# A change to a kernel

A Trainium2 kernel in raw Bass. Each change is traced through the code before it is run; then its result is given, and at the end why.

## The inputs

The reference program's inputs, by name, type and shape:

~~~text
x: float32 [32, 64, 128]
ctx_1024: float32 [32, 64, 128]
mask_1x1xSxS2_bk0: bool [1, 1, 64, 64]
L0_attn_W_Q: float32 [128, 128]
L0_attn_W_K: float32 [128, 128]
L0_attn_W_V: float32 [128, 128]
L0_attn_W_O: float32 [128, 128]
L0_xattn_Wq: float32 [128, 128]
L0_xattn_bq: float32 [128]
L0_xattn_Wk: float32 [128, 128]
L0_xattn_bk: float32 [128]
L0_xattn_Wv: float32 [128, 128]
L0_xattn_bv: float32 [128]
L0_xattn_Wo: float32 [128, 128]
L0_xattn_bo: float32 [128]
L0_ffn_W_in: float32 [2040, 128]
L0_ffn_b_in: float32 [2040]
L0_ffn_W_out: float32 [128, 2040]
~~~

## The kernel

This version passes the check below.

~~~python
from contextlib import ExitStack
import numpy as np
import concourse.bass as bass
from concourse import mybir
F32 = mybir.dt.float32
F32R = mybir.dt.float32r
BF16 = mybir.dt.bfloat16
U8 = mybir.dt.uint8
ACT = mybir.ActivationFunctionType
ALU = mybir.AluOpType
AX_X = mybir.AxisListType.X
P = 128
D = 128
H = 16
HD = D // H
S = 64
B = 32
QUADS = B // 4
GROUPS = 4
TREES = 8
NODES = 255
INNER = 127
UNITS = 2 * TREES
CHUNKS = 4
CT = B * S // CHUNKS
BY_DVE = (13, 15)
SPLIT = 3
EPS = 1e-5
NEG = -1e30
def build(nc, io):
    with ExitStack() as ctx:
        def sb(name, shape, dt=F32):
            return ctx.enter_context(nc.sbuf_tensor(name, shape, dt))
        def bank(name):
            return ctx.enter_context(nc.psum_tensor(name, [P, 512], F32))
        def sem(name):
            return ctx.enter_context(nc.semaphore(name))
        x = sb("x", [P, QUADS, 2, D])
        ident = sb("ident", [P, P])
        ident16 = sb("ident16", [P, P], BF16)
        twice16 = sb("twice16", [P, P], BF16)
        w_qk = sb("w_qk", [P, 2, 2 * D])
        w_v = sb("w_v", [P, 2, 2, D // 2])
        w_o = sb("w_o", [P, 2, D])
        b_qk = sb("b_qk", [P, 2 * D])
        b_v = sb("b_v", [P, D])
        b_o = sb("b_o", [P, D])
        rope_cos = sb("rope_cos", [P, 2, 2, 2 * D])
        rope_sin = sb("rope_sin", [P, 2, 2, 2 * D])
        causal = sb("causal", [P, S], BF16)
        bias_a = sb("bias_a", [P, H, S], BF16)
        bias_b = sb("bias_b", [P, H, S], BF16)
        mask32 = sb("mask32", [P, S // 4], mybir.dt.int32)
        w_in = sb("w_in", [P, TREES * NODES])
        w_out = sb("w_out", [P, UNITS, D])
        b_in = sb("b_in", [P, UNITS])
        ancestor = sb("ancestor", [P, NODES], BF16)
        wanted = sb("wanted", [P, 2])
        head_mask = sb("head_mask", [P, 4])
        half = sb("half", [P, 4])
        stats = sb("stats", [P, 4, 6])
        mean_var = sb("mean_var", [P, 4, 2])
        var_eps = sb("var_eps", [P, 4])
        rstd = sb("rstd", [P, 4])
        carrier = sb("carrier", [P, 1])
        prime = sb("prime", [P, 2])
        silu_first = sb("silu_first", [P, 1])
        warm = sb("warm", [P, 512], BF16)
        xn = sb("xn", [P, 2, 2, D])
        ctx_in = sb("ctx_in", [P, 2, 2, D])
        xT = sb("xT", [P, 2, 4 * D])
        qk = sb("qk", [P, 2, 2, 2 * D])
        rot_a = sb("rot_a", [P, 2, 2 * D])
        rot_b = sb("rot_b", [P, 2, 2 * D])
        qk_rot = sb("qk_rot", [P, 2, 2, 2 * D])
        kT = sb("kT", [P, 2, 4, 2, P])
        qT = sb("qT", [P, 2, 2, P])
        v_blk = sb("v_blk", [P, 2, 4, H // 2, 2, HD + 1])
        row_max = sb("row_max", [P, GROUPS, 8])
        shifted = sb("shifted", [P, GROUPS, 512])
        prob = sb("prob", [P, GROUPS, 512])
        inv_sum = sb("inv_sum", [P, 2 * H])
        o = sb("o", [P, 2, D])
        oT = sb("oT", [P, 2, P])
        xn_f = sb("xn_f", [P, 4, D])
        xf_h = sb("xf_h", [P, CHUNKS, CT], F32R)
        xf_l = sb("xf_l", [P, CHUNKS, CT], F32R)
        w_in_h = sb("w_in_h", [P, TREES * NODES], F32R)
        w_in_l = sb("w_in_l", [P, TREES * NODES], F32R)
        w_out_h = sb("w_out_h", [P, UNITS, D], F32R)
        w_out_l = sb("w_out_l", [P, UNITS, D], F32R)
        act_r = sb("act_r", [P, 8, CT])
        dec_r = sb("dec_r", [P, 4, CT], BF16)
        pick_r = sb("pick_r", [P, 4, CT])
        pick_h = sb("pick_h", [P, 4, CT], F32R)
        pick_l = sb("pick_l", [P, 4, CT], F32R)
        yT = sb("yT", [P, CT])
        score_bank = [bank(f"score{j}") for j in range(GROUPS)]
        turn_bank = [bank(f"turn{j}") for j in range(2)]
        misc_bank = bank("misc")
        pv_bank = bank("pv")
        x_in = [sem("x_in0"), sem("x_in1")]
        const_in = [sem(f"const_in{i}") for i in range(5)]
        ctx_got = [sem("ctx_got0"), sem("ctx_got1")]
        out_done = sem("out_done")
        stats_part = sem("stats_part")
        mean_done = sem("mean_done")
        eps_added = sem("eps_added")
        xn_done = sem("xn_done")
        bo_added = sem("bo_added")
        v_init = sem("v_init")
        mask_done = sem("mask_done")
        qk_got = sem("qk_got")
        v_got = sem("v_got")
        max_done = sem("max_done")
        shift_done = sem("shift_done")
        inv_done = sem("inv_done")
        o_done = sem("o_done")
        x_new = sem("x_new")
        pool_init = sem("pool_init")
        rstd_done = sem("rstd_done")
        rot_done = sem("rot_done")
        rope_done = sem("rope_done")
        first_rope = sem("first_rope")
        warm_init = sem("warm_init")
        xT_ready = sem("xT_ready")
        qk_ready = sem("qk_ready")
        v_ready = sem("v_ready")
        kq_ready = sem("kq_ready")
        score_ready = sem("score_ready")
        turn_ready = sem("turn_ready")
        pv_ready = sem("pv_ready")
        oT_ready = sem("oT_ready")
        proj_ready = sem("proj_ready")
        xT_got = sem("xT_got")
        kq_got = sem("kq_got")
        exp_done = sem("exp_done")
        oT_got = sem("oT_got")
        f_xT_ready = sem("f_xT_ready")
        f_xh_done = sem("f_xh_done")
        f_xl_done = sem("f_xl_done")
        w_high = sem("w_high")
        w_low = sem("w_low")
        logit_ready = sem("logit_ready")
        act_done = sem("act_done")
        dec_done = sem("dec_done")
        count_ready = sem("count_ready")
        picked = sem("picked")
        pick_high = sem("pick_high")
        pick_low = sem("pick_low")
        pick_low_dve = sem("pick_low_dve")
        y_ready = sem("y_ready")
        yT_got = sem("yT_got")
        y_turned = sem("y_turned")
        block = ctx.enter_context(nc.Block())
        def at_least(n, least):
            return not isinstance(n, int) or n >= least
        def unit(c, u):
            return c * UNITS + u
        def rows(u):
            return INNER if u % 2 == 0 else P
        @block.sync
        def _(sp):
            x_view = io["x"].rearrange("(n t p) d -> p n t d", p=P, t=2)
            ctx_view = io["ctx"].rearrange("(n t p) d -> n p t d", p=P, t=2)
            sp.dma_start(x[:, 0:2], x_view[:, 0:2]).then_inc(x_in[0], 16)
            sp.dma_start(ident[:, :], io["ident"]).then_inc(const_in[0], 16)
            sp.dma_start(w_qk[:, :, :], io["w_qk"]).then_inc(const_in[0], 16)
            for t in range(2):
                sp.dma_start(rope_cos[:, :, t, :], io["cos"]).then_inc(const_in[1], 16)
                sp.dma_start(rope_sin[:, :, t, :], io["sin"]).then_inc(const_in[1], 16)
            sp.dma_start(w_v[:, :, :, :], io["w_v"]).then_inc(const_in[2], 16)
            sp.dma_start(head_mask[:, :], io["head_mask"]).then_inc(const_in[2], 16)
            sp.dma_start(ident16[:, :], io["ident16"]).then_inc(const_in[2], 16)
            sp.dma_start(causal[:, :], io["causal"]).then_inc(const_in[2], 16)
            sp.dma_start(w_o[:, :, :], io["w_o"]).then_inc(const_in[2], 16)
            sp.dma_start(x[:, 2:QUADS], x_view[:, 2:QUADS]).then_inc(x_in[1], 16)
            sp.dma_start(mask32[S:P, :], io["mask"]).then_inc(const_in[3], 16)
            sp.dma_start(twice16[:, :], io["twice16"]).then_inc(const_in[3], 16)
            sp.dma_start(bias_a[:, :, :], io["bias_a"]).then_inc(const_in[3], 16)
            sp.dma_start(bias_b[0:S, :, :], io["bias_b"]).then_inc(const_in[3], 16)
            sp.dma_start(b_qk[:, :], io["b_qk"].partition_broadcast(P)).then_inc(const_in[3], 16)
            sp.dma_start(b_v[:, :], io["b_v"].partition_broadcast(P)).then_inc(const_in[3], 16)
            sp.dma_start(b_o[:, :], io["b_o"].partition_broadcast(P)).then_inc(const_in[3], 16)
            sp.dma_start(w_in[:, :], io["w_in"]).then_inc(const_in[4], 16)
            sp.dma_start(w_out[:, :, :], io["w_out"]).then_inc(const_in[4], 16)
            sp.dma_start(b_in[:, :], io["b_in"]).then_inc(const_in[4], 16)
            sp.dma_start(ancestor[0:INNER, :], io["ancestor"]).then_inc(const_in[4], 16)
            sp.dma_start(wanted[:, :], io["wanted"]).then_inc(const_in[4], 16)
            with sp.Fori(0, QUADS // 2) as half_q:
                for p in range(2):
                    q = half_q * 2 + p
                    sp.wait_ge(xT_ready, q + QUADS - 1)
                    sp.dma_start(ctx_in[:, p], ctx_view[q]).then_inc(ctx_got[p], 16)
            out_view = io["out"].rearrange("(c t p) d -> c p t d", p=P, t=4)
            xc = x[:, :, :, :].rearrange("p (c a) t d -> p c (a t) d", a=2)
            with sp.Fori(0, CHUNKS) as c:
                sp.wait_ge(x_new, c + 2 * QUADS + 2)
                sp.dma_start(out_view[c], xc[:, c]).then_inc(out_done, 16)
            sp.wait_ge(out_done, 16 * CHUNKS)
        @block.tensor
        def _(pe):
            mm = nc.tensor.matmul
            def turn_kq(n, p):
                if at_least(n, 1):
                    pe.wait_ge(rope_done, n + 1)
                else:
                    pe.wait_ge(first_rope, 1)
                pe.wait_ge(v_got, n + 1)
                for half_, c0 in enumerate((D, 0)):
                    for t in range(2):
                        c = (2 * half_ + t) * P
                        last = nc.tensor.transpose(misc_bank[:, c:c + P], qk_rot[:, p, t, c0:c0 + D], ident[:, :])
                last.then_inc(kq_ready, 1)
            def turn_x(n, p, cross, bank=misc_bank):
                pe.wait_ge(xn_done, n + 1)
                if at_least(n, 2):
                    pe.wait_ge(kq_got, n)
                for t in range(2):
                    last = nc.tensor.transpose(bank[:, t * P:(t + 1) * P], xn[:, p, t, :], ident[:, :])
                if cross:
                    pe.wait_ge(ctx_got[p], n * 8 - 8 * (QUADS + p) + 16)
                    for t in range(2):
                        last = nc.tensor.transpose(bank[:, (2 + t) * P:(3 + t) * P],
                                                   ctx_in[:, p, t, :], ident[:, :])
                last.then_inc(xT_ready, 1)
            def project_qk(n, p, cross, bank=misc_bank):
                pe.wait_ge(xT_got, n + 1)
                for t in range(2):
                    at = bank[:, t * 2 * D:(t + 1) * 2 * D]
                    if cross:
                        mm(at[:, 0:D], xT[:, p, t * P:(t + 1) * P], w_qk[:, 1, 0:D], start=True, stop=True)
                        last = mm(at[:, D:2 * D], xT[:, p, (2 + t) * P:(3 + t) * P], w_qk[:, 1, D:2 * D],
                                  start=True, stop=True)
                    else:
                        last = mm(at, xT[:, p, t * P:(t + 1) * P], w_qk[:, 0, :], start=True, stop=True)
                last.then_inc(qk_ready, 1)
            def project_v(n, p, cross, bank=misc_bank):
                pe.wait_ge(qk_got, n + 1)
                for b in range(4):
                    c = (2 * P if cross else 0) + b * S
                    for a in range(2):
                        last = mm(bank[S * a:S * a + S, b * S:(b + 1) * S], xT[:, p, c:c + S],
                                  w_v[:, int(cross), a, :], start=True, stop=True)
                last.then_inc(v_ready, 1)
            def biases(cross, groups):
                for j in groups:
                    out = score_bank[j]
                    if cross:
                        both = out[:, :].rearrange("p (t i k) -> p t i k", t=2, i=4)
                        for k, table in enumerate((bias_a, bias_b)):
                            bias = table[:, 4 * j:4 * j + 4, :].unsqueeze(1).to_broadcast([P, 2, 4, S])
                            mm(both, twice16[:, :], bias, start=(k == 0), stop=False, skip_group_check=True)
                    else:
                        mm(out[:, :].rearrange("p (a k) -> p a k", k=S), ident16[:, :],
                           causal[:, :].unsqueeze(1).to_broadcast([P, 8, S]), start=True, stop=False,
                           skip_group_check=True)
            def scores(n, p, groups):
                if groups[0] == 0:
                    pe.wait_ge(kq_got, n + 1)
                for t in range(2):
                    for j in groups:
                        r = slice(32 * j, 32 * j + 32)
                        for b in range(2):
                            last = mm(score_bank[j][S * b:S * b + S, t * 256:(t + 1) * 256],
                                      qT[r, p, t, S * b:S * b + S], kT[r, p, :, t, S * b:S * b + S],
                                      start=False, stop=True, skip_group_check=True)
                        if t == 1:
                            last.then_inc(score_ready, 1)
            def turn_scores(s, j):
                pe.wait_ge(shift_done, s * 4 + j + 1)
                if j >= 2:
                    pe.wait_ge(exp_done, s * 4 + j - 1)
                for c in range(4):
                    last = nc.tensor.transpose(turn_bank[j % 2][:, c * P:(c + 1) * P],
                                               shifted[:, j, c * P:(c + 1) * P], ident[:, :])
                last.then_inc(turn_ready, 1)
            def attend(s, p, j):
                pe.wait_ge(exp_done, s * 4 + j + 1)
                if j == 0:
                    pe.wait_ge(x_new, s + 1)
                for t in range(2):
                    for m in range(2):
                        pair = 2 * j + m
                        c = (t * 8 + pair) * 2 * (HD + 1)
                        for b in range(2):
                            q0 = (2 * t + m) * P + S * b
                            last = mm(pv_bank[S * b:S * b + S, c:c + 2 * (HD + 1)], prob[:, j, q0:q0 + S],
                                      v_blk[:, p, 2 * t + b, pair, :, :].rearrange("p a e -> p (a e)"), start=True, stop=True)
                if j == 3:
                    last.then_inc(pv_ready, 1)
            def turn_o(s):
                pe.wait_ge(o_done, s + 1)
                for t in range(2):
                    last = nc.tensor.transpose(pv_bank[:, t * P:(t + 1) * P], o[:, t, :], ident[:, :])
                last.then_inc(oT_ready, 1)
            def project_o(s, cross):
                pe.wait_ge(oT_got, s + 1)
                for t in range(2):
                    last = mm(pv_bank[:, t * D:(t + 1) * D], oT[:, t, :], w_o[:, int(cross), :],
                              start=True, stop=True)
                last.then_inc(proj_ready, 1)
            def step(s, p, c0, c1, c2):
                attends, scoring, projects = c0 is not None, c1 is not None, c2 is not None
                if attends:
                    turn_scores(s, 0)
                    turn_scores(s, 1)
                if scoring:
                    turn_kq(s + 1, 1 - p)
                if attends:
                    attend(s, p, 0)
                    for j in range(2, 4):
                        turn_scores(s, j)
                        attend(s, p, j - 1)
                if scoring:
                    biases(c1, (0,))
                if attends:
                    attend(s, p, 3)
                if projects:
                    turn_x(s + 2, p, c2)
                if scoring:
                    biases(c1, (1, 2) if c1 else (1, 2))
                if projects:
                    project_qk(s + 2, p, c2)
                if scoring:
                    scores(s + 1, 1 - p, (0, 1))
                if attends:
                    turn_o(s)
                if scoring:
                    biases(c1, (3,))
                if projects:
                    project_v(s + 2, p, c2)
                if attends:
                    project_o(s, c0)
                if scoring:
                    scores(s + 1, 1 - p, (2, 3))
            def f_turn_x(c):
                pe.wait_ge(xn_done, c + 2 * QUADS + 1)
                if isinstance(c, int):
                    pe.wait_ge(kq_got, 2 * QUADS)
                for t in range(4):
                    last = nc.tensor.transpose(misc_bank[:, t * P:(t + 1) * P], xn_f[:, t, :], ident[:, :])
                last.then_inc(f_xT_ready, 1)
            def logits(c, u):
                if u >= 2 or at_least(c, 1):
                    pe.wait_ge(act_done, unit(c, u - 1))
                r, n0 = rows(u), (u % UNITS // 2) * NODES + (u % 2) * INNER
                for k, (w, v) in enumerate(((w_in_h, xf_h), (w_in_h, xf_l), (w_in_l, xf_h))):
                    last = mm(score_bank[u % 2][0:r, :], w[:, n0:n0 + r], v[:, c + u // UNITS, :], start=(k == 0), stop=(k == 2))
                last.then_inc(logit_ready, 1)
            count_bank = [score_bank[2], score_bank[3], turn_bank[0], turn_bank[1]]
            def counts(c, u):
                pe.wait_ge(dec_done, c * TREES + u // 2 + 1)
                r, n0 = rows(u), (u % 2) * INNER
                mm(count_bank[u % 4][0:r, :], ancestor[0:INNER, n0:n0 + r], dec_r[0:INNER, (u // 2) % 4, :],
                   start=True, stop=True).then_inc(count_ready, 1)
            def out_product(c, u):
                if isinstance(c, int) and c == CHUNKS - 1 and u in BY_DVE:
                    pe.wait_ge(pick_low_dve, BY_DVE.index(u) + 1)
                elif isinstance(c, int) and c == CHUNKS - 1:
                    pe.wait_ge(pick_low, unit(c, u + 1) - sum(v < u for v in BY_DVE))
                else:
                    pe.wait_ge(pick_low, unit(c, u + 1))
                if u == 0 and isinstance(c, int) and c == 0:
                    pe.wait_ge(x_new, 2 * QUADS + 1)
                elif u == 0:
                    pe.wait_ge(yT_got, c)
                r = rows(u)
                parts = ((w_out_h, pick_h), (w_out_h, pick_l), (w_out_l, pick_h))
                for k, (w, v) in enumerate(parts):
                    last = mm(pv_bank[:, :], w[0:r, u, :], v[0:r, u % 4, :], start=(u == 0 and k == 0),
                              stop=(u == UNITS - 1 and k == 2))
                if u == UNITS - 1:
                    last.then_inc(y_ready, 1)
            def turn_y(c):
                pe.wait_ge(yT_got, c + 1)
                for t in range(4):
                    last = nc.tensor.transpose(misc_bank[:, t * P:(t + 1) * P], yT[:, t * P:(t + 1) * P], ident[:, :])
                last.then_inc(y_turned, 1)
            def beat(c, u, more):
                if u + 2 < UNITS or more:
                    counts(c, u + 2)
                if u == UNITS - 4 and more:
                    pe.wait_ge(f_xl_done, c + 2)
                if u + 4 < UNITS or more:
                    logits(c, u + 4)
                if u == 9 and more:
                    pe.wait_ge(x_new, c + 2 * QUADS + 1)
                    f_turn_x(c + 1)
                if u >= 1:
                    out_product(c, u - 1)
                elif at_least(c, 1):
                    out_product(c - 1, UNITS - 1)
            def first_beats(c):
                for u in range(SPLIT):
                    beat(c, u, True)
            def raise_clock(products):
                for k in range(products):
                    mm(pv_bank[:, :], warm[:, 0:P], warm[:, :], start=True, stop=True)
            pe.wait_ge(warm_init, 1)
            raise_clock(11)
            pe.wait_ge(const_in[0], 32)
            turn_x(0, 0, False)
            project_qk(0, 0, False)
            turn_x(1, 1, False, turn_bank[0])
            project_qk(1, 1, False, turn_bank[0])
            pe.wait_ge(const_in[2], 80)
            project_v(0, 0, False)
            biases(False, (0, 1))
            turn_kq(0, 0)
            project_v(1, 1, False, turn_bank[0])
            raise_clock(4)
            scores(0, 0, (0, 1))
            biases(False, (2, 3))
            raise_clock(2)
            scores(0, 0, (2, 3))
            pe.wait_ge(v_got, 2)
            with pe.Fori(0, QUADS // 2 - 1) as pair:
                for p in range(2):
                    step(pair * 2 + p, p, False, False, False)
            step(QUADS - 2, 0, False, False, True)
            pe.wait_ge(const_in[3], 112)
            pe.wait_ge(mask_done, 1)
            step(QUADS - 1, 1, False, True, True)
            with pe.Fori(QUADS // 2, QUADS - 1) as pair:
                for p in range(2):
                    step(pair * 2 + p, p, True, True, True)
            step(2 * QUADS - 2, 0, True, True, None)
            f_turn_x(0)
            last_q = 2 * QUADS - 1
            turn_scores(last_q, 0)
            turn_scores(last_q, 1)
            attend(last_q, 1, 0)
            turn_scores(last_q, 2)
            attend(last_q, 1, 1)
            turn_scores(last_q, 3)
            attend(last_q, 1, 2)
            pe.wait_ge(w_low, 2)
            pe.wait_ge(f_xl_done, 1)
            logits(0, 0)
            attend(last_q, 1, 3)
            logits(0, 1)
            pe.wait_ge(const_in[4], 80)
            counts(0, 0)
            counts(0, 1)
            turn_o(last_q)
            logits(0, 2)
            logits(0, 3)
            project_o(last_q, True)
            first_beats(0)
            with pe.Fori(0, CHUNKS - 1) as c:
                for u in range(SPLIT, UNITS):
                    beat(c, u, True)
                first_beats(c + 1)
                turn_y(c)
            for u in range(SPLIT, UNITS):
                beat(CHUNKS - 1, u, False)
            out_product(CHUNKS - 1, UNITS - 1)
            turn_y(CHUNKS - 1)
        @block.scalar
        def _(act):
            copy = nc.scalar.copy
            def exps(s, j):
                act.wait_ge(turn_ready, s * 4 + j + 1)
                nc.scalar.activation(prob[:, j, :], turn_bank[j % 2][:, :], ACT.Exp).then_inc(exp_done, 1)
            def get_k(p, i):
                nc.scalar.activation(kT[:, p, i].rearrange("p t k -> p (t k)"), misc_bank[:, 0:2 * P],
                                     ACT.Copy, scale=head_mask[:, i:i + 1])
            def get_q(p):
                copy(qT[:, p, :, :].rearrange("p t k -> p (t k)"), misc_bank[:, 2 * P:4 * P]).then_inc(kq_got, 1)
            def get_xT(n, p, cross, bank=misc_bank):
                act.wait_ge(xT_ready, n + 1)
                w = 4 * P if cross else 2 * P
                copy(xT[:, p, 0:w], bank[:, 0:w]).then_inc(xT_got, 1)
            def get_oT(s):
                act.wait_ge(oT_ready, s + 1)
                copy(oT[:, :, :].rearrange("p t k -> p (t k)"), pv_bank[:, 0:2 * P]).then_inc(oT_got, 1)
            def step(s, p, c0, c1, c2, spare=None):
                attends, scoring, projects = c0 is not None, c1 is not None, c2 is not None
                if attends:
                    exps(s, 0)
                    exps(s, 1)
                if scoring:
                    act.wait_ge(kq_ready, s + 2)
                    get_k(1 - p, 0)
                    get_k(1 - p, 1)
                if attends:
                    exps(s, 2)
                if scoring:
                    get_k(1 - p, 2)
                    get_k(1 - p, 3)
                if attends:
                    exps(s, 3)
                if scoring:
                    get_q(1 - p)
                if projects:
                    get_xT(s + 2, p, c2)
                if spare is not None:
                    spare()
                if attends:
                    get_oT(s)
            get_xT(0, 0, False)
            get_xT(1, 1, False, turn_bank[0])
            act.wait_ge(const_in[2], 80)
            act.wait_ge(kq_ready, 1)
            for i in range(GROUPS):
                get_k(0, i)
            get_q(0)
            with act.Fori(0, QUADS // 2 - 1) as pair:
                for p in range(2):
                    step(pair * 2 + p, p, False, False, False)
            act.wait_ge(const_in[4], 80)
            step(QUADS - 2, 0, False, False, True,
                 spare=lambda: copy(w_in_h[:, :], w_in[:, :]).then_inc(w_high, 1))
            step(QUADS - 1, 1, False, True, True,
                 spare=lambda: copy(w_out_h[:, :, :], w_out[:, :, :]).then_inc(w_high, 1))
            with act.Fori(QUADS // 2, QUADS - 1) as pair:
                for p in range(2):
                    step(pair * 2 + p, p, True, True, True)
            def f_x(c):
                act.wait_ge(f_xT_ready, c + 1)
                copy(xf_h[:, c, :], misc_bank[:, :]).then_inc(f_xh_done, 1)
            def silu(c, u):
                r, v = rows(u), u % UNITS
                act.wait_ge(logit_ready, unit(c, u + 1))
                if isinstance(c, int) and (c, u) == (0, 0):
                    act.wait_ge(dec_done, 1)
                nc.scalar.activation(act_r[0:r, u % 8, :], score_bank[u % 2][0:r, :], ACT.Silu,
                                     bias=b_in[0:r, v:v + 1]).then_inc(act_done, 1)
            def high(c, u):
                act.wait_ge(picked, unit(c, u + 1))
                copy(pick_h[0:rows(u), u % 4, :], pick_r[0:rows(u), u % 4, :]).then_inc(pick_high, 1)
            def beat(c, u, more):
                if u == 10 and more:
                    f_x(c + 1)
                if u + 4 < UNITS or more:
                    silu(c, u + 4)
                if u == 0 and at_least(c, 1):
                    get_y(c - 1)
                if u + 2 < UNITS or more:
                    high(c, u + 2)
            def get_y(c):
                act.wait_ge(y_ready, c + 1)
                copy(yT[:, :], pv_bank[:, :]).then_inc(yT_got, 1)
            step(2 * QUADS - 2, 0, True, True, None)
            f_x(0)
            for j in range(GROUPS):
                exps(2 * QUADS - 1, j)
            act.wait_ge(pool_init, 1)
            nc.scalar.activation(silu_first[:, :], half[:, 0:1], ACT.Silu)
            silu(0, 0)
            silu(0, 1)
            silu(0, 2)
            get_oT(2 * QUADS - 1)
            high(0, 0)
            silu(0, 3)
            high(0, 1)
            for u in range(SPLIT):
                beat(0, u, True)
            with act.Fori(0, CHUNKS - 1) as c:
                for u in range(SPLIT, UNITS):
                    beat(c, u, True)
                for u in range(SPLIT):
                    beat(c + 1, u, True)
            for u in range(SPLIT, UNITS):
                beat(CHUNKS - 1, u, False)
            get_y(CHUNKS - 1)
        @block.vector
        def _(dve):
            tt, ts = nc.vector.tensor_tensor, nc.vector.tensor_scalar
            def moments(n, tiles):
                tile_stats(tiles)
                all_stats(n, len(tiles))
            def tile_stats(tiles):
                for t, tile in enumerate(tiles):
                    last = nc.vector.bn_stats(stats[:, t, :], tile)
                last.then_inc(stats_part, 1)
            def all_stats(n, k):
                if at_least(n, 1):
                    dve.wait_ge(xn_done, n)
                dve.wait_ge(stats_part, n + 1)
                nc.vector.memset(carrier[:, :], 0.0)
                for t in range(k):
                    last = nc.vector.bn_aggr(mean_var[:, t, :], stats[:, t, :])
                last.then_inc(mean_done, 1)
                dve.wait_ge(mean_done, n + 1)
                ts(var_eps[:, 0:k], mean_var[:, 0:k, 1], EPS, None, ALU.add).then_inc(eps_added, 1)
            def norm(n, tiles, outs):
                dve.wait_ge(rstd_done, n + 1)
                scale(tiles, outs, range(len(tiles))).then_inc(xn_done, 1)
            def scale(tiles, outs, some):
                for t in some:
                    last = ts(outs[t], tiles[t], mean_var[:, t, 0:1], rstd[:, t:t + 1], ALU.subtract, ALU.mult)
                return last
            def norm_quad(n, p, cross):
                q = n - QUADS if cross else n
                tiles = [x[:, q, t, :] for t in range(2)]
                moments(n, tiles)
                if at_least(n, 2):
                    dve.wait_ge(xT_ready, n - 1)
                norm(n, tiles, [xn[:, p, t, :] for t in range(2)])
                if cross:
                    dve.wait_ge(xn_done, n + 1)
                    tt(x[:, q], x[:, q], b_o[:, :].unsqueeze(1).to_broadcast([P, 2, D]), ALU.add).then_inc(bo_added, 1)
            def get_qk(n, p, cross, bank=misc_bank):
                dve.wait_ge(qk_ready, n + 1)
                if at_least(n, 2):
                    dve.wait_ge(rope_done, n - 1)
                got = bank[:, :].rearrange("p (t c) -> p t c", t=2)
                if cross:
                    last = tt(qk[:, p], got, b_qk[:, :].unsqueeze(1).to_broadcast([P, 2, 2 * D]), ALU.add)
                else:
                    last = nc.vector.tensor_copy(qk[:, p], got)
                last.then_inc(qk_got, 1)
            def get_v(n, p, cross, bank=misc_bank):
                dve.wait_ge(v_ready, n + 1)
                got = bank[:, 0:4 * S].rearrange("p (b h e) -> p b h e", b=4, e=HD)
                bias = b_v[:, :].rearrange("p (h a e) -> p h a e", a=2, e=HD)
                for a in range(2):
                    r = slice(S * a, S * a + S)
                    to, src = v_blk[r, p, :, :, a, 0:HD], got[r]
                    if cross:
                        last = tt(to, src, bias[r, :, a, :].unsqueeze(1).to_broadcast([S, 4, H // 2, HD]), ALU.add)
                    else:
                        last = nc.vector.tensor_copy(to, src)
                last.then_inc(v_got, 1)
            def shift(n, j):
                dve.wait_ge(score_ready, n * 4 + j + 1)
                if at_least(n, 1):
                    dve.wait_ge(shift_done, n * 4 + j - 3)
                got = score_bank[j][:, :].rearrange("p (a k) -> p a k", k=S)
                nc.vector.reduce_max(row_max[:, j, :], got, AX_X).then_inc(max_done, 1)
                dve.wait_ge(max_done, n * 4 + j + 1)
                tt(shifted[:, j, :].rearrange("p (a k) -> p a k", k=S), got,
                   row_max[:, j, :].unsqueeze(2).to_broadcast([P, 8, S]), ALU.subtract).then_inc(shift_done, 1)
            def normalise(s):
                dve.wait_ge(pv_ready, s + 1)
                dve.wait_ge(x_new, s + 1)
                got = pv_bank[:, 0:2 * H * (HD + 1)].rearrange("p (a e) -> p a e", e=HD + 1)
                nc.vector.reciprocal(inv_sum[:, :].unsqueeze(2), got[:, :, HD:HD + 1]).then_inc(inv_done, 1)
                dve.wait_ge(inv_done, s + 1)
                tt(o[:, :, :].rearrange("p t (h e) -> p (t h) e", e=HD), got[:, :, 0:HD],
                   inv_sum[:, :].unsqueeze(2).to_broadcast([P, 2 * H, HD]), ALU.mult).then_inc(o_done, 1)
            def residual(s, cross):
                q = s - QUADS if cross else s
                dve.wait_ge(proj_ready, s + 1)
                if cross:
                    dve.wait_ge(bo_added, q + 1)
                at = x[:, q].rearrange("p t d -> p (t d)")
                tt(at, pv_bank[:, 0:2 * D], at, ALU.add).then_inc(x_new, 1)
            def rope_first():
                dve.wait_ge(const_in[1], 64)
                dve.wait_ge(qk_ready, 1)
                got = misc_bank[:, :]
                cos = rope_cos[:, 0].rearrange("p t c -> p (t c)")
                sin = rope_sin[:, 0].rearrange("p t c -> p (t c)")
                ra = rot_a[:, :, :].rearrange("p t c -> p (t c)")
                rb = rot_b[:, :, :].rearrange("p t c -> p (t c)")
                def pairs(v):
                    return v.rearrange("p (h a) -> p h a", a=2)
                tt(ra, got, cos, ALU.mult)
                tt(pairs(rb), pairs(got)[:, :, ::-1], pairs(sin), ALU.mult).then_inc(qk_got, 1)
                dve.wait_ge(qk_got, 1)
                tt(qk_rot[:, 0].rearrange("p t c -> p (t c)"), ra, rb, ALU.add).then_inc(first_rope, 1)
            def step(s, p, c0, c1, c2):
                attends, scoring, projects = c0 is not None, c1 is not None, c2 is not None
                if projects:
                    norm_quad(s + 2, p, c2)
                if attends:
                    normalise(s)
                if projects:
                    get_qk(s + 2, p, c2)
                if scoring:
                    shift(s + 1, 0)
                    shift(s + 1, 1)
                if projects:
                    get_v(s + 2, p, c2)
                if attends:
                    residual(s, c0)
                if scoring:
                    shift(s + 1, 2)
                    shift(s + 1, 3)
            nc.vector.memset(warm[:, :], 0.0).then_inc(warm_init, 1)
            nc.vector.memset(v_blk[:, :, :, :, :, :].rearrange("p a b h c e -> p (a b h c e)"), 0.0).then_inc(v_init, 1)
            nc.vector.memset(inv_sum[:, :], 1.0).then_inc(x_new, 1)
            dve.wait_ge(v_init, 1)
            for a in range(2):
                for p in range(2):
                    last = nc.vector.memset(v_blk[S * a:S * a + S, p, :, :, a, HD:HD + 1], 1.0)
            last.then_inc(v_init, 1)
            dve.wait_ge(v_init, 2)
            dve.wait_ge(x_in[0], 16)
            norm_quad(0, 0, False)
            norm_quad(1, 1, False)
            rope_first()
            get_v(0, 0, False)
            get_qk(1, 1, False, turn_bank[0])
            get_v(1, 1, False, turn_bank[0])
            for j in range(GROUPS):
                shift(0, j)
            dve.wait_ge(x_in[1], 16)
            dve.wait_ge(const_in[3], 112)
            ts(bias_b[S:P, :, :], mask32[S:P, :].bitcast(U8).unsqueeze(1).to_broadcast([S, H, S]), 1.0, -NEG,
               ALU.subtract, ALU.mult).then_inc(mask_done, 1)
            with dve.Fori(0, QUADS // 2 - 1) as pair:
                for p in range(2):
                    step(pair * 2 + p, p, False, False, False)
            step(QUADS - 2, 0, False, False, True)
            step(QUADS - 1, 1, False, True, True)
            with dve.Fori(QUADS // 2, QUADS - 1) as pair:
                for p in range(2):
                    step(pair * 2 + p, p, True, True, True)
            xc = x[:, :, :, :].rearrange("p (c a) t d -> p c (a t d)", a=2)
            def f_tiles(c):
                return [xc[:, c, t * D:(t + 1) * D] for t in range(4)]
            xn_f_tiles = [xn_f[:, t, :] for t in range(4)]
            def f_norm(c):
                norm(c + 2 * QUADS, f_tiles(c), xn_f_tiles)
            def f_x_low(c):
                dve.wait_ge(f_xh_done, c + 1)
                tt(xf_l[:, c, :], misc_bank[:, :], xf_h[:, c, :].bitcast(F32), ALU.subtract).then_inc(f_xl_done, 1)
            moments(2 * QUADS, f_tiles(0))
            normalise(2 * QUADS - 2)
            f_norm(0)
            for j in range(3):
                shift(2 * QUADS - 1, j)
            residual(2 * QUADS - 2, True)
            shift(2 * QUADS - 1, 3)
            f_x_low(0)
            def decide(c, u):
                if isinstance(c, int) and (c, u) == (0, 0):
                    dve.wait_ge(logit_ready, 1)
                else:
                    dve.wait_ge(act_done, unit(c, u + 1))
                v = u % UNITS
                ts(dec_r[0:INNER, (u // 2) % 4, :], score_bank[u % 2][0:INNER, :], b_in[0:INNER, v:v + 1], 0.0,
                   ALU.add, ALU.is_gt).then_inc(dec_done, 1)
            count_bank = [score_bank[2], score_bank[3], turn_bank[0], turn_bank[1]]
            def pick(c, u):
                r = rows(u)
                dve.wait_ge(act_done, unit(c, u + 1))
                dve.wait_ge(count_ready, unit(c, u + 1))
                nc.vector.scalar_tensor_tensor(
                    out=pick_r[0:r, u % 4, :], in0=count_bank[u % 4][0:r, :], scalar=wanted[0:r, u % 2:u % 2 + 1],
                    in1=act_r[0:r, u % 8, :], op0=ALU.is_equal, op1=ALU.mult).then_inc(picked, 1)
            def beat(c, u, more):
                if u + 2 < UNITS or more:
                    pick(c, u + 2)
                if u == 10 and more:
                    f_x_low(c + 1)
                if u % 2 == 0 and (u + 4 < UNITS or more):
                    decide(c, u + 4)
                if u == 3 and more:
                    tile_stats(f_tiles(c + 1))
                if u == 4 and more:
                    all_stats(c + 2 * QUADS + 1, 4)
                if u == 6 and more:
                    dve.wait_ge(rstd_done, c + 2 * QUADS + 2)
                    scale(f_tiles(c + 1), xn_f_tiles, (0, 1))
                if u == 7 and more:
                    scale(f_tiles(c + 1), xn_f_tiles, (2, 3)).then_inc(xn_done, 1)
            def low(u):
                dve.wait_ge(pick_high, unit(CHUNKS - 1, u + 1))
                tt(pick_l[:, u % 4, :], pick_r[:, u % 4, :], pick_h[:, u % 4, :].bitcast(F32),
                   ALU.subtract).then_inc(pick_low_dve, 1)
            def f_residual(c):
                dve.wait_ge(y_turned, c + 1)
                tt(xc[:, c, :], misc_bank[:, :], xc[:, c, :], ALU.add).then_inc(x_new, 1)
            dve.wait_ge(const_in[4], 80)
            decide(0, 0)
            normalise(2 * QUADS - 1)
            pick(0, 0)
            pick(0, 1)
            decide(0, 2)
            residual(2 * QUADS - 1, True)
            dve.wait_ge(x_new, 2 * QUADS + 1)
            for u in range(SPLIT):
                beat(0, u, True)
            with dve.Fori(0, CHUNKS - 1) as c:
                for u in range(SPLIT, UNITS):
                    beat(c, u, True)
                for u in range(SPLIT):
                    beat(c + 1, u, True)
                f_residual(c)
            for u in range(SPLIT, UNITS):
                beat(CHUNKS - 1, u, False)
                if u == UNITS - 4:
                    low(UNITS - 3)
                if u == UNITS - 3:
                    low(UNITS - 1)
            f_residual(CHUNKS - 1)
        @block.gpsimd
        def _(pool):
            tt, ts = nc.gpsimd.tensor_tensor, nc.gpsimd.tensor_scalar
            def invert(n, k):
                pool.wait_ge(eps_added, n + 1)
                tt(rstd[:, 0:k], var_eps[:, 0:k], half[:, 0:k], ALU.pow).then_inc(rstd_done, 1)
            def rope(n, p, cross):
                a = int(cross)
                pool.wait_ge(qk_got, n + 1)
                if at_least(n, 1):
                    pool.wait_ge(rope_done, n)
                if at_least(n, 2):
                    pool.wait_ge(kq_ready, n - 1)
                flat = qk[:, p].rearrange("p t c -> p (t c)")
                cos = rope_cos[:, a].rearrange("p t c -> p (t c)")
                sin = rope_sin[:, a].rearrange("p t c -> p (t c)")
                ra = rot_a[:, :, :].rearrange("p t c -> p (t c)")
                rb = rot_b[:, :, :].rearrange("p t c -> p (t c)")
                tt(ra, flat, cos, ALU.mult)
                if cross:
                    def pairs(v):
                        return v.rearrange("p (h a e) -> p h a e", a=2, e=HD // 2)
                    tt(pairs(rb), pairs(flat)[:, :, ::-1, :], pairs(sin), ALU.mult).then_inc(rot_done, 1)
                else:
                    def pairs(v):
                        return v.rearrange("p (h a) -> p h a", a=2)
                    tt(pairs(rb), pairs(flat)[:, :, ::-1], pairs(sin), ALU.mult).then_inc(rot_done, 1)
                pool.wait_ge(rot_done, n + 1)
                tt(qk_rot[:, p].rearrange("p t c -> p (t c)"), ra, rb, ALU.add).then_inc(rope_done, 1)
            def weight_low(k):
                w, h, lo = ((w_in[:, :], w_in_h[:, :], w_in_l[:, :]),
                            (w_out[:, :, :], w_out_h[:, :, :], w_out_l[:, :, :]))[k]
                pool.wait_ge(w_high, k + 1)
                tt(lo, w, h.bitcast(F32), ALU.subtract).then_inc(w_low, 1)
            nc.gpsimd.memset(half[:, :], -0.5).then_inc(pool_init, 1)
            nc.gpsimd.memset(prime[:, 0:1], 0.0).then_inc(rot_done, 1)
            nc.gpsimd.memset(prime[:, 1:2], 0.0).then_inc(rope_done, 1)
            pool.wait_ge(pool_init, 1)
            invert(0, 2)
            invert(1, 2)
            pool.wait_ge(const_in[1], 64)
            pool.wait_ge(first_rope, 1)
            rope(1, 1, False)
            with pool.Fori(1, QUADS // 2) as pair:
                for p in range(2):
                    invert(pair * 2 + p, 2)
                    rope(pair * 2 + p, p, False)
            for p in range(2):
                invert(QUADS + p, 2)
                rope(QUADS + p, p, True)
                weight_low(p)
            with pool.Fori(QUADS // 2 + 1, QUADS) as pair:
                for p in range(2):
                    invert(pair * 2 + p, 2)
                    rope(pair * 2 + p, p, True)
            invert(2 * QUADS, 4)
            def low(c, u):
                r = rows(u)
                pool.wait_ge(pick_high, unit(c, u + 1))
                tt(pick_l[0:r, u % 4, :], pick_r[0:r, u % 4, :], pick_h[0:r, u % 4, :].bitcast(F32),
                   ALU.subtract).then_inc(pick_low, 1)
            with pool.Fori(0, CHUNKS - 1) as c:
                for u in range(UNITS):
                    low(c, u)
                    if u == 5:
                        invert(c + 2 * QUADS + 1, 4)
            for u in range(UNITS):
                if u not in BY_DVE:
                    low(CHUNKS - 1, u)
def constants():
    bf = mybir.dt.np(BF16)
    f = np.float32
    k = np.arange(HD // 2, dtype=f)
    inv_self = (f(10000.0) ** (f(-2.0) * k / f(HD))).astype(f)
    inv_cross = (1.0 / 10000.0 ** (np.arange(0, HD, 2, dtype=f) / HD)).astype(f)
    pos = (np.arange(P) % S).astype(f)
    cos, sin = np.zeros((2, P, 2, 2, H, HD), f)
    ang = pos[:, None] * inv_self
    cos[:, 0] = np.repeat(np.cos(ang), 2, -1)[:, None, None]
    sin[:, 0] = np.stack([-np.sin(ang), np.sin(ang)], -1).reshape(P, HD)[:, None, None]
    ang = pos[:, None] * inv_cross
    cos[:, 1] = np.concatenate([np.cos(ang), np.cos(ang)], -1)[:, None, None]
    sin[:, 1] = np.concatenate([-np.sin(ang), np.sin(ang)], -1)[:, None, None]
    scale = f(HD ** -0.5)
    cos[:, :, 0] *= scale
    sin[:, :, 0] *= scale
    i = np.arange(S)
    causal = np.where(i[None, :] <= i[:, None], 0.0, NEG)
    slopes = (2.0 ** (-2.0 ** (-(np.log2(H) - 3)) * np.arange(1, H + 1, dtype=f))).astype(f)
    dist = -np.abs(i[:, None] - i[None, :]).astype(f)
    alibi = slopes[None, :, None] * dist[:, None, :]
    hi = alibi.astype(bf)
    mid = (alibi - hi.astype(f)).astype(bf)
    lo = (alibi - hi.astype(f) - mid.astype(f)).astype(bf)
    anc = np.zeros((INNER, NODES), f)
    wanted = np.zeros((P, 2), f)
    for node in range(NODES):
        at, ones = node, 0
        while at > 0:
            up, side = (at - 1) // 2, (at - 1) % 2
            anc[up, node] = -1.0 if side else 1.0
            ones += side
            at = up
        wanted[node if node < INNER else node - INNER, int(node >= INNER)] = -ones
    eye = np.eye(S)
    return {
        "head_mask": (np.arange(P)[:, None] // HD % 4 == np.arange(4)).astype(f),
        "ident": np.eye(P, dtype=f), "ident16": np.eye(P).astype(bf), "twice16": np.block([[eye, eye], [eye, eye]]).astype(bf),
        "cos": cos.reshape(P, 2, 2 * D), "sin": sin.reshape(P, 2, 2 * D),
        "causal": np.concatenate([causal, causal]).astype(bf),
        "bias_a": np.concatenate([hi, mid]), "bias_b": lo,
        "ancestor": anc.astype(bf), "wanted": wanted,
    }
def kernel(**inputs):
    import concourse.bacc as bacc
    from concourse.bass_utils import run_bass_kernel_spmd
    a = {k: np.asarray(v) for k, v in inputs.items()}
    b_in = a["L0_ffn_b_in"].reshape(TREES, NODES)
    unit_bias = np.zeros((P, TREES, 2), b_in.dtype)
    unit_bias[0:INNER, :, 0] = b_in[:, 0:INNER].T
    unit_bias[:, :, 1] = b_in[:, INNER:].T
    w_out = a["L0_ffn_W_out"].T.reshape(TREES, NODES, D)
    unit_out = np.zeros((P, TREES, 2, D), w_out.dtype)
    unit_out[0:INNER, :, 0] = w_out[:, 0:INNER].transpose(1, 0, 2)
    unit_out[:, :, 1] = w_out[:, INNER:].transpose(1, 0, 2)
    arrays = {
        "x": a["x"].reshape(B * S, D),
        "ctx": a["ctx_1024"].reshape(B * S, D),
        "mask": a["mask_1x1xSxS2_bk0"].reshape(S, S).view(np.int32),
        "w_qk": np.stack([np.concatenate([a["L0_attn_W_Q"].T, a["L0_attn_W_K"].T], 1),
                          np.concatenate([a["L0_xattn_Wq"].T, a["L0_xattn_Wk"].T], 1)], 1),
        "w_v": np.stack([a[k].T.reshape(D, H // 2, 2, HD).transpose(0, 2, 1, 3).reshape(D, 2, D // 2)
                         for k in ("L0_attn_W_V", "L0_xattn_Wv")], 1),
        "w_o": np.stack([a["L0_attn_W_O"].T, a["L0_xattn_Wo"].T], 1),
        "b_qk": np.concatenate([a["L0_xattn_bq"], a["L0_xattn_bk"]]),
        "b_v": a["L0_xattn_bv"],
        "b_o": a["L0_xattn_bo"],
        "w_in": a["L0_ffn_W_in"].T,
        "w_out": unit_out.reshape(P, UNITS, D),
        "b_in": unit_bias.reshape(P, UNITS),
        **constants(),
    }
    arrays = {k: np.ascontiguousarray(v) for k, v in arrays.items()}
    nc = bacc.Bacc("TRN2", target_bir_lowering=False, num_devices=1)
    io = {k: nc.dram_tensor(f"in_{k}", v.shape, mybir.dt.from_np(v.dtype), kind="ExternalInput").ap()
          for k, v in arrays.items()}
    io["out"] = nc.dram_tensor("out_x", (B * S, D), F32, kind="ExternalOutput").ap()
    build(nc, io)
    r = run_bass_kernel_spmd(nc, [{f"in_{k}": v for k, v in arrays.items()}], core_ids=[0])
    return r.results[0]["out_x"].reshape(B, S, D)
~~~

## The check

Each version is built for the chip and then run in the instruction-level simulator with its race detector on. The run must end, and the outputs must be finite and agree with the reference within bounds. A version can fail by a data race, a semaphore race, a deadlock, NaN or inf, wrong values, a read of memory that it has not written, or a refusal by the build. The simulator fills memory that was never written with NaN and refuses most reads of bytes that still belong to an earlier tile.

## Change 1, to the kernel above

~~~diff
--- before.py
+++ after.py
@@ -23,7 +23,7 @@
 UNITS = 2 * TREES
 CHUNKS = 4
 CT = B * S // CHUNKS
-BY_DVE = (13, 15)
+BY_DVE = (13, 14, 15)
 SPLIT = 3
 EPS = 1e-5
 NEG = -1e30
@@ -761,7 +761,8 @@
                     scale(f_tiles(c + 1), xn_f_tiles, (2, 3)).then_inc(xn_done, 1)
             def low(u):
                 dve.wait_ge(pick_high, unit(CHUNKS - 1, u + 1))
-                tt(pick_l[:, u % 4, :], pick_r[:, u % 4, :], pick_h[:, u % 4, :].bitcast(F32),
+                r = rows(u)
+                tt(pick_l[0:r, u % 4, :], pick_r[0:r, u % 4, :], pick_h[0:r, u % 4, :].bitcast(F32),
                    ALU.subtract).then_inc(pick_low_dve, 1)
             def f_residual(c):
                 dve.wait_ge(y_turned, c + 1)
@@ -787,6 +788,7 @@
                 if u == UNITS - 4:
                     low(UNITS - 3)
                 if u == UNITS - 3:
+                    low(UNITS - 2)
                     low(UNITS - 1)
             f_residual(CHUNKS - 1)
         @block.gpsimd
~~~

### Trace

1. The diff, in order.
 - `BY_DVE = (13, 14, 15)`: moves the last chunk's low part of unit 14 from Pool to the vector engine. It touches the Pool tail loop, `out_product`'s index and count for `pick_low_dve` and `pick_low`.
 - `low(u)` on the vector engine: rows limited to `rows(u)`, so 127 for u=13? `rows` gives `INNER if u % 2 == 0 else P`, so 128 for 13 and 15, 127 for 14. Buffers `pick_l`, `pick_r`, `pick_h`.
 - New `low(UNITS - 2)` before `low(UNITS - 1)` after beat 13: waits `pick_high`, increments `pick_low_dve`.

2. Which `pick_low_dve` value does each consumer wait for? `BY_DVE.index(u) + 1` gives 13→1, 14→2, 15→3. The vector order is low(13) after beat 12, then low(14), low(15) after beat 13. Increments 1, 2, 3 come in that order from one engine, whose queue the Trainium skill calls strict FIFO. The counts match.

3. `pick_low` waits in the last chunk: for u≤12, `unit(3,u+1) - 0`, so u=12 waits 48+13=61. Pool increments: three full chunks give 48, then u=0..12 gives 61 in all. Units 13, 14 and 15 skip it. `unit(c, u+1)` at 62 or above is waited on only when `u` is not in `BY_DVE`, which no longer occurs. Count met.

4. Is there a deadlock in the tail? low(14) waits `pick_high` ≥ unit(3,15)=63; low(15) waits 64. The scalar engine does `high(3, u+2)` in beat u: high(14) at beat 12, high(15) at beat 13. high(14) waits `picked` ≥ 63, and pick(3,14) is issued by vector beat 12; pick(3,15) by beat 13. Both precede low(14) in vector program order (beat 13 is done, then the lows). The picks need `act_done` 63 and 64, and `count_ready` 63 and 64. PE counts(14) is in beat 12, counts(15) in beat 13; in those beats out_product(11) and out_product(12) follow. Before them stand out_product(10) at beat 11, needing `pick_low` 59 from Pool, and out_product(11) at beat 12, before counts(15), needing 60. Neither depends on the vector's new low. The vector's low(13) after beat 12 waits `pick_high` 62, with high(13) in scalar beat 11. No cycle.

5. Slots: low(14) writes `pick_l[0:127, 2]`. The previous writer is Pool's low(3,10) and the previous reader is PE out_product(10). Is the vector ordered after that read? Pool's low(10) bumps `pick_low` to 59, out_product(10) reads slot 2 at PE beat 11. The vector's own waits: pick(3,15) waited `count_ready` 64, from counts(15) in PE beat 13, which follows out_product(11) in beat 12, hence after out_product(10). PE matmuls start and complete in program order per the Trainium skill's TensorE page, so `count_ready` 64 implies those reads finished. For low(14), beat 13's pick(15) precedes it in the vector queue, and its wait on `count_ready` 64 covers slot 2. Even `count_ready` 63 (counts(14), beat 12) follows out_product(10) in beat 11. low(15) writes slot 3; out_product(11) is PE beat 12, before counts(15). low(13), slot 1, predecessor out_product(9) in beat 10, before counts(14) at 63, already waited by pick(14). All WAR closes.

6. WAW against Pool's low(10) closes through `pick_low` 59 → out_product(10) → `count_ready`. Reads: `pick_r[0:127,2]` was written by pick(14) on the vector itself; `pick_high` 63 implies high(14), which waited `picked` 63, so visibility passes via semaphores. `pick_h` slot 2 likewise.

7. Could a later writer overwrite `pick_r` or `pick_h` slot 2? No unit after 15 exists, so neither is rewritten. Does Pool's full-chunk `low(2,14)` on slot 2 count? It is older, consumed by out_product(2,14).

8. Rows: out_product(14) reads `pick_l[0:127, 2]`, `rows(14)`=127; low(14) writes 0:127, high(14) writes 0:127, pick 0:127. No unwritten row is read. With the former full-partition form row 127 would have been read too; `[0:r]` avoids it. For 13 and 15, r=128, identical to before. Operands are SBUF, F32 in and F32R out, all start at partition 0, a form low(13) already uses, so no differing quadrants.

9. Semaphore race: `pick_low_dve` has only vector increments, ordered in queue; waits at 1, 2, 3 are met by single sequences. `pick_low` has only Pool ones. `f_residual` follows, waiting `y_turned` 4; the end of PE needs `pick_low_dve` 3, issued before. Closed.

10. The riskiest new access is the vector write of `pick_l[0:127, 2, :]` over a slot Pool wrote and PE read; `dve.wait_ge(count_ready, unit(c, u + 1))` in pick(15) closes it. Every count matches, so the forecast is a pass.

Verdict before the run: it passes the check (chance of passing: 95 in 100).

### Result

The version passed the check.

## Why change 1 passed

A near version read memory that it had not written, or went out of bounds:

~~~text
RuntimeError: Attempt to read data for sbuf tensor pick_r (id: 62) accessed memory that's partially uninitialized
~~~

From that version to this one:

~~~diff
--- before.py
+++ after.py
@@ -762,5 +762,6 @@
             def low(u):
                 dve.wait_ge(pick_high, unit(CHUNKS - 1, u + 1))
-                tt(pick_l[:, u % 4, :], pick_r[:, u % 4, :], pick_h[:, u % 4, :].bitcast(F32),
+                r = rows(u)
+                tt(pick_l[0:r, u % 4, :], pick_r[0:r, u % 4, :], pick_h[0:r, u % 4, :].bitcast(F32),
                    ALU.subtract).then_inc(pick_low_dve, 1)
             def f_residual(c):
~~~

The easiest place to break is row 127. Unit 14 is even, so `rows(14)` is 127. `pick` writes `pick_r[0:r, u % 4, :]`, and `high` writes `pick_h[0:rows(u), u % 4, :]`. Slot 2 serves units 2, 6, 10 and 14, all even, so row 127 of slot 2 is never written in either buffer.

The line `r = rows(u)`, with the operands cut to `0:r`, keeps `low(14)` on rows 0 to 126. The near version kept `pick_r[:, u % 4, :]` and failed with "accessed memory that's partially uninitialized" on `pick_r`. Those operand slices are the only difference between the versions. The message names no unit, but `rows` gives 128 for units 13 and 15, so the edit changes only the call `low(14)`. In the earlier kernel the full slice was safe because the vector engine took only units 13 and 15, whose 128 rows fill slots 1 and 3.

The rule comes from the code and the message: in the simulator, a read by the vector engine may cover only rows written earlier.

The move itself holds because `BY_DVE.index(u) + 1` gives 1, 2, 3 in the order of the increments. `count_ready` 64, awaited in `pick(3, 15)`, follows `out_product(3, 10)`, the last reader of slot 2 of `pick_l` before `low(14)` writes it.

The trace in hindsight. The forecast was right. Step 8 decided it: writer, reader and `rows(14)` all stop at 127, and the full-partition form would have read row 127. It did not list the units that share slot 2, but all four are even, so its conclusion stands. Steps 2 to 5 recount correctly: `pick_low_dve` 1, 2, 3; `pick_low` 61 for unit 12; `pick_high` 63 and 64; `pick_low` 59 before the slot's last read ahead of `low(14)`. The pass settles the doubts over deadlock, semaphore counts and reuse of slot 2 in the simulator only; a chip run is not run. No step rested on left-out lines.

To carry over. When a unit of work moves to another engine's helper, compare the helper's partition range with the rows that the moved unit's producers write, over every unit that shares its buffer slot.
